# A change to a kernel

A Trainium2 kernel in raw Bass. Each change is traced through the code before it is run; then its result is given, and at the end why.

## The inputs

From the reference program:

~~~python
kernel_name = 'mk_sandwich_d2_jaxref_r4_7f4602'
~~~

The reference program's inputs, by name, type and shape:

~~~text
L0_attn_x: float32 [8, 512, 256]
L0_attn_ln1_w: float32 [256]
L0_attn_ln1_b: float32 [256]
L0_attn_Wqk: float32 [64, 256]
L0_attn_bqk: float32 [64]
L0_attn_Wv: float32 [512, 256]
L0_attn_bv: float32 [512]
L0_attn_Wg: float32 [512, 256]
L0_attn_bg: float32 [512]
L0_attn_Wo: float32 [256, 512]
L0_attn_bo: float32 [256]
L0_attn_ln2_w: float32 [256]
L0_attn_ln2_b: float32 [256]
L0_attn_gamma: float32 [4, 64]
L0_attn_beta: float32 [4, 64]
L0_attn_pos_emb: float32 [65]
L0_ffn_W_r: float32 [256, 256]
L0_ffn_W_k: float32 [256, 256]
L0_ffn_W_v: float32 [256, 256]
L0_ffn_mu_r: float32 [256]
L0_ffn_mu_k: float32 [256]
L1_attn_w_qkv: float32 [768, 256]
L1_attn_wq_map: float32 [16, 16]
L1_attn_bq_map: float32 [16]
L1_attn_wk_map: float32 [16, 16]
L1_attn_bk_map: float32 [16]
L1_attn_w_out: float32 [256, 256]
L1_ffn_wg: float32 [256, 8]
L1_ffn_w1: float32 [8, 256, 512]
L1_ffn_w3: float32 [8, 256, 512]
L1_ffn_w2: float32 [8, 512, 256]
~~~

## The kernel

This version passes the check below. Parts that the changes do not touch are left out, as marked.

~~~python
import numpy as np
from contextlib import ExitStack
import concourse.bass as bass
from concourse import mybir
F32 = mybir.dt.float32
F32R = mybir.dt.float32r
BF16 = mybir.dt.bfloat16
I32 = mybir.dt.int32
ALU = mybir.AluOpType
ACT = mybir.ActivationFunctionType
AX = mybir.AxisListType
B, T, D = 8, 512, 256
P = 128
TT = T // P
# ... lines 15 to 24 left out
NE, CAP, HID = 8, 1024, 512
class Steps:
# ... lines 27 to 31 left out
    def did(self, ins):
        ins.then_inc(self.sem, 1)
        self.count += 1
# ... lines 35 to 39 left out
    def loop(self, lo, hi, body, per):
        first = self.count
        with self.eng.Fori(lo, hi) as i:
            self.reg, self.per, self.lo = i, per, lo
            body(i)
        assert self.count - first == per, (self.count - first, per)
        self.reg, self.count = None, first + per * (hi - lo)
def tile_of(x, b, t):
    return x[:, bass.ds(b * (TT * D) + t * D, D)]
def batch_of(x, b):
    return x[:, bass.ds(b * (TT * D), TT * D)]
class Norm:
# ... lines 52 to 64 left out
    def stats(self, nc, steps, tiles, var_ready, twice=False, minus=False):
        for t in range(len(tiles)):
            steps.did(nc.vector.bn_stats(self.st[:, t, :], tiles[t]))
        steps.settle()
        steps.did(nc.vector.tensor_tensor(self.dif[:, :], self.st[:, :, 1], self.st[:, :, 4], ALU.subtract))
        steps.did(nc.vector.tensor_tensor(self.sum[:, :], self.st[:, :, 1], self.st[:, :, 4], ALU.add))
        steps.did(nc.vector.tensor_tensor(self.cv[:, :], self.st[:, :, 2], self.st[:, :, 5], ALU.add))
        steps.settle()
        steps.did(nc.vector.tensor_tensor(self.sq[:, :], self.dif[:, :], self.dif[:, :], ALU.mult))
        steps.did(nc.vector.tensor_scalar(self.mean[:, :], self.sum[:, :], -0.5 if minus else 0.5, None, ALU.mult))
        steps.settle()
        steps.did(nc.vector.scalar_tensor_tensor(out=self.v[:, :], in0=self.sq[:, :], scalar=D / 4.0,
                                                 in1=self.cv[:, :], op0=ALU.mult, op1=ALU.add))
        steps.settle()
        a, e = (1 + EPS, EPS * EPS) if twice else (1.0, EPS)
        nc.vector.tensor_scalar(self.var[:, :], self.v[:, :], a / D, e, ALU.mult, ALU.add).then_inc(var_ready, 1)
    STATS_STEPS = TT + 6
    def root(self, pool, rstd_ready):
        pool.tensor_tensor(self.rstd[:, :], self.var[:, :], self.mhalf[:, :], ALU.pow).then_inc(rstd_ready, 1)
    def root_shift(self, pool, rstd_ready, at, shift_ready):
        self.root(pool, rstd_ready)
        pool.wait_ge(rstd_ready, at)
# ... lines 87 to 89 left out
    def apply(self, nc, out, in_, t):
        return nc.vector.tensor_scalar(out, in_, self.mean[:, t:t + 1], self.rstd[:, t:t + 1],
                                       ALU.subtract, ALU.mult)
def gau_layer(nc, s, w):
    x, nm, bank, ident = s.x, s.norm, s.bank, s.ident
    with ExitStack() as ctx:
# ... lines 96 to 129 left out
        zn = sb("zn", [P, TT, D])
# ... lines 131 to 137 left out
        var_ready, rstd_ready = sem("var_ready"), sem("rstd_ready")
# ... lines 139 to 148 left out
        def _(sp):
            sp.dma_start(batch_of(x, 0), w["x"][0]).then_inc(x_first, 16)
# ... lines 151 to 162 left out
            for b in range(1, B):
                sp.dma_start(batch_of(x, b), w["x"][b]).then_inc(x_rest, 16)
            sp.wait_ge(dve_step, Norm.STATS_STEPS + 3)
            sp.dma_start(rel_dram, rel_row[0, :]).then_inc(rel_out, 16)
            sp.wait_ge(rel_out, 16)
            for g in range(2):
                sp.dma_start(rel_flip[g * GROUP:(g + 1) * GROUP, :],
                             bass.AP(tensor=rel_dram.tensor, offset=0, ap=[[1, GROUP], [1, GROUP]])).then_inc(rel_in, 16)
        W_EARLY, W_LATE, W_ROWS = 16 * 7, 16 * 5, 16 * 6
        @block.gpsimd
        def _(pool):
            pool.memset(nm.mhalf[:, :], -0.5).then_inc(fill, 1)
            pool.memset(s.norm2.mhalf[:, :], -0.5).then_inc(fill, 1)
# ... lines 176 to 178 left out
            pool.wait_ge(var_ready, 1)
            nm.root(pool, rstd_ready)
            def rest(b, at):
                pool.wait_ge(var_ready, at)
                nm.root(pool, rstd_ready)
                pool.wait_ge(zn_ready, TT * b + TT)
                pool.tensor_tensor(wz[:, :, :], zn[:, :, :], ln2[:, 0:1, :].to_broadcast([P, TT, D]), ALU.mult)\
                    .then_inc(wz_ready, 1)
                pool.wait_ge(var_ready, at + 1)
                nm.root(pool, rstd_ready)
            def body(b, first=False, last=False):
                for j in (1, 0):
                    pool.wait_ge(lin_ready, 2 * b + 2 - j)
                    pool.tensor_tensor(lcos[:, j, :], lin[:, j, :], cos[:, :], ALU.mult).then_inc(lcos_ready, 1)
                if not first:
                    rest(b - 1, 3 * b)
                if not last:
                    pool.wait_ge(var_ready, 3 * b + 2)
                    nm.root(pool, rstd_ready)
            body(0, first=True)
            with pool.Fori(1, B - 1) as b:
# ... lines 200 to 203 left out
        def _(act):
# ... lines 205 to 218 left out
            def body(b, last=False):
                act.wait_ge(qk_done, b + 1)
                nc.scalar.activation(sT[:, :], bank[2][:, :], ACT.Silu, bias=bqk[:, :]).then_inc(s_ready, 1)
                for t in range(TT):
                    act.wait_ge(v_biased, TT * b + t + 1)
                    nc.scalar.activation(v[:, t, :], v[:, t, :], ACT.Silu).then_inc(v_ready, 1)
                for e in range(EC):
                    if e == 3:
                        act.wait_ge(kv_done, b + 1)
                        nc.scalar.activation(kv[QK:P, :], bank[7][QK:P, :], ACT.Copy, scale=1.0 / T).then_inc(kv_ready, 1)
                    if e == 2:
                        act.wait_ge(kT_done, b + 1)
                        nc.scalar.activation(k_tok[:, :, :], bank[7][:, :].rearrange("p (t n) -> p t n", t=TT),
                                             ACT.Copy).then_inc(k_ready, 1)
                    act.wait_ge(g_done, EC * b + e + 1)
                    nc.scalar.activation(gT[:, e, :], bank[5 + e % 2][:, :], ACT.Silu, bias=bg[:, e:e + 1])\
                        .then_inc(g_ready, 1)
                if not last:
                    move_xn(b + 1)
            nc.scalar.preload_act_table(ACT.Silu)
            move_xn(0)
            with act.Fori(0, B - 1) as b:
# ... lines 241 to 243 left out
        def _(dve):
            steps = s.steps.on(dve)
            def front_stats(b):
                nm.stats(nc, steps, [tile_of(x, b, t) for t in range(TT)], var_ready, twice=True)
            def front_norm(b, at):
                dve.wait_ge(rstd_ready, at)
                for t in range(TT):
                    nm.apply(nc, z[:, t * D:(t + 1) * D], tile_of(x, b, t), t).then_inc(z_ready, 1)
            def rest_stats(b):
                dve.wait_ge(y_moved, TT // 2 * (b + 1))
                nm.stats(nc, steps, [y[:, t, :] for t in range(TT)], var_ready)
            def rest_norm(at):
                dve.wait_ge(rstd_ready, at)
                for t in range(TT):
                    nm.apply(nc, zn[:, t, :], y[:, t, :], t).then_inc(zn_ready, 1)
            def rest_affine(b):
                dve.wait_ge(wz_ready, b + 1)
                steps.did(nc.vector.tensor_tensor(y[:, :, :], wz[:, :, :], ln2[:, 1:2, :].to_broadcast([P, TT, D]), ALU.add))
                steps.settle()
                nm.stats(nc, steps, [y[:, t, :] for t in range(TT)], var_ready)
            def rest_add(b, at):
                dve.wait_ge(rstd_ready, at)
                for t in range(TT):
                    steps.did(nm.apply(nc, zn[:, t, :], y[:, t, :], t))
                steps.settle()
                steps.did(nc.vector.tensor_tensor(batch_of(x, b), batch_of(x, b),
                                                  zn[:, :, :].rearrange("p t c -> p (t c)"), ALU.add))
            REST = 2 * Norm.STATS_STEPS + TT + 2
            def body(b, first=False, last=False):
                dve.wait_ge(s_ready, b + 1)
                for j in (1, 0):
                    nc.vector.tensor_scalar(lin[:, j, :], sT[:, :], gamma[:, j:j + 1], beta[:, j:j + 1],
                                            ALU.mult, ALU.add).then_inc(lin_ready, 1)
                for t in range(TT):
                    dve.wait_ge(v_done, TT * b + t + 1)
                    nc.vector.tensor_tensor(v[:, t, :], bank[5 + t % 2][:, :], bv_row[:, :], ALU.add)\
# ... lines 280 to 287 left out
                for i, j in enumerate((1, 0)):
                    dve.wait_ge(lcos_ready, 2 * b + i + 1)
                    nc.vector.tensor_tensor(rope[:, j, :], lcos[:, j, :], lsin[:, j, :], ALU.add).then_inc(rope_ready, 1)
# ... lines 291 to 295 left out
                for g in range(2):
                    rows = slice(g * GROUP, (g + 1) * GROUP)
                    steps.did(nc.vector.scalar_tensor_tensor(
                        out=sim[rows, :, :], in0=bank[2][rows, :].rearrange("p (t i) -> p t i", t=TT)[:, :, rows],
                        scalar=1.0 / GROUP, in1=rel[rows, :, :].to_broadcast([GROUP, TT, GROUP]), op0=ALU.mult, op1=ALU.add))
# ... lines 301 to 315 left out
                for i in range(TT // 2):
                    dve.wait_ge(y_done, TT // 2 * b + i + 1)
                    nc.vector.tensor_tensor(y[:, 2 * i:2 * i + 2, :], bank[5 + i][:, :].rearrange("p (t c) -> p t c", t=2),
                                            bo_row[:, :].rearrange("p (a c) -> p a c", a=1).to_broadcast([P, 2, D]),
                                            ALU.add).then_inc(y_moved, 1)
            BODY = 4 + Norm.STATS_STEPS + REST
# ... lines 322 to 335 left out
            steps.loop(1, B - 1, body, BODY)
# ... lines 337 to 342 left out
        def _(pe):
# ... lines 344 to 419 left out
            with pe.Fori(0, B - 1) as b:
                body(b)
            body(B - 1, final=True)
def mix_layer(nc, s, w):
    x, nm, nm2, bank, ident = s.x, s.norm, s.norm2, s.bank, s.ident
    with ExitStack() as ctx:
# ... lines 426 to 437 left out
        zn = sb("zn", [P, TT, D])
        w_in, fill = sem("w_in"), sem("fill")
        var_ready, rstd_ready = sem("var_ready"), sem("rstd_ready")
# ... lines 441 to 455 left out
        def _(pool):
            pool.memset(zT[:, :, 0:1], 0.0).then_inc(fill, 1)
            pool.wait_ge(fill, 1)
            def root_z(b):
                pool.wait_ge(var_ready, b + 1)
                nm.root(pool, rstd_ready)
            def body(b, last=False):
                if not last:
                    root_z(b + 1)
                for m in range(KC):
                    pool.wait_ge(k_ready, KC * b + m + 1)
                    pool.tensor_tensor(kaT[:, m, :], kT[:, m, :], kT[:, m, :], ALU.mult).then_inc(ka_ready, 1)
                pool.wait_ge(yvar_ready, b + 1)
                nm2.root_shift(pool, yrstd_ready, b + 1, yshift_ready)
            root_z(0)
            with pool.Fori(0, B - 1) as b:
# ... lines 472 to 474 left out
        def _(act):
# ... lines 476 to 479 left out
            def body(b, first=False, last=False):
                if not first:
                    norm_y(b - 1)
                for m in range(KC):
                    act.wait_ge(k_done, KC * b + m + 1)
                    nc.scalar.activation(kT[:, m, :], bank[2 + m][:, :], ACT.Relu).then_inc(k_ready, 1)
                for i in range(TT // 2):
                    act.wait_ge(r_done, TT // 2 * b + i + 1)
                    if not first:
                        act.wait_ge(y_ready, TT // 2 * b)
                    nc.scalar.activation(r[:, 2 * i:2 * i + 2, :], bank[4 + i][:, :].rearrange("p (t c) -> p t c", t=2),
                                         ACT.Sigmoid).then_inc(r_ready, 1)
                if not last:
                    move_zT(b + 1)
            def norm_y(b):
                act.wait_ge(yshift_ready, b + 1)
                for t in range(TT):
                    nm2.scaled(nc, zn[:, t, :], y[:, t, :], t).then_inc(zn_ready, 1)
# ... lines 498 to 500 left out
            with act.Fori(1, B - 1) as b:
# ... lines 502 to 505 left out
        def _(dve):
            steps = s.steps.on(dve)
            def front_stats(b):
                nm.stats(nc, steps, [tile_of(x, b, t) for t in range(TT)], var_ready)
            def front_norm(b):
                dve.wait_ge(rstd_ready, b + 1)
                for t in range(TT):
                    nm.apply(nc, z[:, t * D:(t + 1) * D], tile_of(x, b, t), t).then_inc(z_ready, 1)
            def shift(b):
# ... lines 515 to 518 left out
                for i, (dst, ready) in enumerate(((xkT, xk_ready), (xrT, xr_ready))):
                    for k in range(KC):
                        nc.vector.scalar_tensor_tensor(out=dst[:, k, :], in0=dT[:, k, :], scalar=mu[:, 1 - i, k:k + 1],
                                                       in1=zT[:, k, 0:T], op0=ALU.mult, op1=ALU.add).then_inc(ready, 1)
            def gate(b):
# ... lines 524 to 529 left out
                nm2.stats(nc, steps, [y[:, t, :] for t in range(TT)], yvar_ready, minus=True)
            def rest(b):
                dve.wait_ge(zn_ready, TT * b + TT)
                nc.vector.tensor_tensor(batch_of(x, b), batch_of(x, b),
                                        zn[:, :, :].rearrange("p t c -> p (t c)"), ALU.add).then_inc(sum_ready, 1)
            def body(b, first=False, last=False):
                if not last:
                    front_stats(b + 1)
                    front_norm(b + 1)
                if not first:
                    rest(b - 1)
                if not last:
                    shift(b + 1)
                gate(b)
# ... lines 544 to 549 left out
            steps.loop(1, B - 1, body, KC + 2 * Norm.STATS_STEPS)
# ... lines 551 to 553 left out
        def _(pe):
# ... lines 555 to 561 left out
            def body(b, first=False, last=False):
                pe.wait_ge(xk_ready, KC * b + KC)
                for m in range(KC):
                    for k in range(KC):
                        mm = nc.tensor.matmul(bank[2 + m][:, :], wk[:, k, m * P:(m + 1) * P], xkT[:, k, :],
                                              start=k == 0, stop=k == KC - 1)
                    mm.then_inc(k_done, 1)
                pe.wait_ge(xr_ready, KC * b + KC)
                for t in range(TT):
                    for k in range(KC):
                        mm = nc.tensor.matmul(bank[4 + t // 2][:, (t % 2) * D:(t % 2 + 1) * D],
                                              xrT[:, k, t * P:(t + 1) * P], wr[:, k, :], start=k == 0, stop=k == KC - 1)
                    if t % 2:
                        mm.then_inc(r_done, 1)
                if not last:
                    trans_z(b + 1)
                pe.wait_ge(ka_ready, KC * b + KC)
                if not first:
                    pe.wait_ge(y_ready, TT // 2 * b)
                for t in range(TT):
                    for m in range(KC):
                        mm = nc.tensor.matmul(bank[6 + t // 2][:, (t % 2) * D:(t % 2 + 1) * D],
                                              kaT[:, m, t * P:(t + 1) * P], wv[:, m, :], start=m == 0, stop=m == KC - 1)
                    if t % 2:
                        mm.then_inc(kv_done, 1)
# ... lines 587 to 589 left out
            with pe.Fori(1, B - 1) as b:
                body(b)
            body(B - 1, last=True)
def hedgehog_layer(nc, s, w):
    x, nm, bank, ident = s.x, s.norm, s.bank, s.ident
    NF = 2 * HEADS * 2 * HD
    QW = NF // 2
    with ExitStack() as ctx:
# ... lines 598 to 621 left out
        zn = sb("zn", [P, TT, D])
# ... lines 623 to 625 left out
        var_ready, rstd_ready = sem("var_ready"), sem("rstd_ready")
# ... lines 627 to 650 left out
        def _(pool):
# ... lines 652 to 655 left out
            pool.wait_ge(var_ready, 1)
            nm.root(pool, rstd_ready)
# ... lines 658 to 664 left out
            def body(b, first=False, last=False):
                for t in range(TT):
                    g = TT * b + t
                    if not (last and t == TT - 1):
                        args(g + 1)
                    for i in range(HPC // 2):
                        pool.wait_ge(odd_moved, HPC // 2 * g + i + 1)
                        pool.tensor_tensor(att[:, 2 * i + 1, :, :], att[:, 2 * i + 1, :, :],
                                           causal[:, :, :].to_broadcast([P, FC, P]), ALU.mult).then_inc(odd_ready, 1)
                    if t == 0 and not last:
                        pool.wait_ge(var_ready, 2 * b + (2 if first else 1))
                        nm.root(pool, rstd_ready)
                    if t == 1 and not first:
                        pool.wait_ge(var_ready, 2 * b + (1 if last else 2))
                        nm.root(pool, rstd_ready)
            args(0)
            body(0, first=True)
            with pool.Fori(1, B - 1) as b:
                body(b)
            body(B - 1, last=True)
            pool.wait_ge(var_ready, 2 * B)
            nm.root(pool, rstd_ready)
        @block.scalar
        def _(act):
# ... lines 689 to 711 left out
            def body(b, first=False, last=False):
                for t in range(TT):
                    g = TT * b + t
                    nxt = not (last and t == TT - 1)
                    if not (first and t < 2):
                        move_o(g - 2, (t - 2) % TT, b)
                    for i, dst in enumerate((qT, kT)):
                        act.wait_ge(fT_done, 2 * g + i + 1)
                        copy(dst[:, :], bank[i][:, :], fT_ready)
                    if nxt:
                        move_v(g + 1, (t + 1) % 2)
                    for i in range(HPC // 2):
                        act.wait_ge(sc_done, HPC * g + 2 * i + 2)
                        copy(att[:, 2 * i + 1, :, :], bank[5][:, :].rearrange("p (c i) -> p c i", c=FC), odd_moved)
                        if i == 0 and nxt:
                            exps(g + 1)
                    if t == 2 and not last:
                        move_zT(b + 1)
                    move_yu(g)
                    if not (first and t == 0):
                        move_yT(g - 1)
# ... lines 733 to 740 left out
            with act.Fori(1, B - 1) as b:
# ... lines 742 to 747 left out
        def _(dve):
            steps = s.steps.on(dve)
            def front_stats(b):
                nm.stats(nc, steps, [tile_of(x, b, t) for t in range(TT)], var_ready)
            def front_norm(b, at):
                dve.wait_ge(rstd_ready, at)
                for t in range(TT):
                    nm.apply(nc, z[:, t * D:(t + 1) * D], tile_of(x, b, t), t).then_inc(z_ready, 1)
            def rest_stats(b):
                dve.wait_ge(o_ready, TT * b + TT)
                nm.stats(nc, steps, [o[:, t, :] for t in range(TT)], var_ready)
            def rest_norm(b, at):
                dve.wait_ge(rstd_ready, at)
                for t in range(TT):
                    nm.apply(nc, zn[:, t, :], o[:, t, :], t).then_inc(o_read, 1)
            def rest_add(b):
                dve.wait_ge(o_read, TT * b + TT)
                steps.did(nc.vector.tensor_tensor(batch_of(x, b), batch_of(x, b),
                                                  zn[:, :, :].rearrange("p t c -> p (t c)"), ALU.add))
            def project(g):
                dve.wait_ge(p_done, g + 1)
                nc.vector.tensor_tensor(p[:, :, :].rearrange("p (m h) e -> p m h e", m=2),
                                        bank[2][:, :].rearrange("p (m h e) -> p m h e", m=2, h=HEADS),
                                        bias[:, :, :, :].to_broadcast([P, 2, HEADS, HD]), ALU.add).then_inc(p_ready, 1)
# ... lines 772 to 774 left out
            def softmax(g, par):
                dve.wait_ge(exp_ready, g + 1)
                e = ex[:, :, :, :].rearrange("p h s e -> p (h s) e")
                steps.did(nc.vector.tensor_reduce(tot[:, :, 0], e, AX.X, ALU.add))
# ... lines 779 to 792 left out
            def body(b, first=False, last=False):
                for t in range(TT):
# ... lines 795 to 819 left out
                    for r in range(HPC):
                        rs, cs = slice(r * 2 * HD, (r + 1) * 2 * HD), slice(r * VW, (r + 1) * VW)
                        block_r = state[rs, :, r * 2 * HD:r * 2 * HD + VW]
                        if t < TT - 1:
                            nc.vector.tensor_tensor(block_r, block_r, b_st[rs, 0:HEADS * VW].rearrange(
                                "p (c n) -> p c n", c=FC)[:, :, cs], ALU.add).then_inc(st_ready, 1)
# ... lines 826 to 833 left out
            BODY = TT * 4 + 1 + 2 * Norm.STATS_STEPS
            dve.wait_ge(fill, 3)
            body(0, first=True)
            steps.loop(1, B - 1, body, BODY)
# ... lines 838 to 843 left out
        def _(pe):
# ... lines 845 to 956 left out
            with pe.Fori(1, B - 1) as b:
# ... lines 958 to 966 left out
BLK = CAP // P
BITS = 30
ROUNDS = BITS // 2
def route(nc, s, w):
    x, norms, bank, ident = s.x, (s.norm, s.norm2), s.bank, s.ident
    GE = G_TILES * NE
    with ExitStack() as ctx:
# ... lines 974 to 985 left out
        unit = sb("unit", [P, ROUNDS])
        next_cand = sb("next_cand", [P, ROUNDS * 3], I32)
# ... lines 988 to 990 left out
        inc, low, cand = sb("inc", [P, 1], I32), sb("low", [P, 1], I32), sb("cand", [P, 3], I32)
# ... lines 992 to 1009 left out
        pair = sb("pair", [P, NE, 2, BLK])
        w_in, c_in, fill = sem("w_in"), sem("c_in"), sem("fill")
        var_ready, rstd_ready, z_ready = sem("var_ready"), sem("rstd_ready"), sem("z_ready")
# ... lines 1013 to 1023 left out
        acc_rows = s.acc_dram.rearrange("(g p) c -> p g c", p=P)
        @block.sync
        def _(sp):
# ... lines 1027 to 1033 left out
            with sp.Fori(0, B // 2) as i:
                for par in range(2):
                    b = 2 * i + par
                    sp.wait_ge(z_ready, TT * b + TT)
                    sp.dma_start(z_rows[:, bass.ds(TT * b, TT), 0:D], z[:, par, :].rearrange("p (t c) -> p t c", t=TT))\
                        .then_inc(z_out[par], 16)
                    sp.dma_start(acc_rows[:, bass.ds(TT * b, TT), :], zeros[:, :].rearrange("p (t c) -> p t c", t=TT))\
# ... lines 1041 to 1048 left out
        def _(pool):
            pool.memset(zeros[:, :], 0.0).then_inc(fill, 1)
            with pool.Fori(0, B // 2) as i:
                for par in range(2):
                    pool.wait_ge(var_ready, 2 * i + par + 1)
                    norms[par].root(pool, rstd_ready)
# ... lines 1055 to 1063 left out
        def _(act):
            nc.scalar.preload_act_table(ACT.Exp)
            with act.Fori(0, B) as b:
# ... lines 1067 to 1077 left out
                nc.scalar.activation(hot_lo[:, e % 2, G_TILES - LATE:G_TILES, :], off[:, e % 2, :, :], ACT.Relu,
                                     bias=1.0, scale=-1.0).then_inc(hot_late, 1)
        @block.vector
        def _(dve):
            steps = s.steps.on(dve)
            def stats(b, par):
                norms[par].stats(nc, steps, [tile_of(x, b, t) for t in range(TT)], var_ready)
            def norm(i, par):
                b = 2 * i + par
                dve.wait_ge(rstd_ready, b + 1)
                dve.wait_ge(z_out[par], 16 * i)
                dve.wait_ge(zT_done, 2 * KC * i)
                for t in range(TT):
                    norms[par].apply(nc, z[:, par, t * D:(t + 1) * D], tile_of(x, b, t), t).then_inc(z_ready, 1)
            def norm_pair(i, last=False):
                stats(2 * i + 1, 1)
                norm(i, 0)
                if not last:
                    stats(2 * i + 2, 0)
                norm(i, 1)
            stats(0, 0)
            steps.loop(0, B // 2 - 1, norm_pair, 2 * Norm.STATS_STEPS)
            norm_pair(B // 2 - 1, last=True)
            logits = bank[2][:, 0:GE].rearrange("p (g e) -> p g e", e=NE)
            wide = [P, G_TILES, NE]
            dve.wait_ge(logits_done, B)
            steps.did(nc.vector.tensor_reduce(top[:, :, 0], logits, AX.X, ALU.max))
            steps.settle()
            nc.vector.tensor_tensor(score[:, :, :], logits, top[:, :, :].to_broadcast(wide), ALU.subtract).then_inc(shifted, 1)
            dve.wait_ge(exp_ready, 1)
            steps.did(nc.vector.tensor_reduce(esum[:, :, 0], score[:, :, :], AX.X, ALU.add))
            steps.settle()
            steps.did(nc.vector.reciprocal(rsum[:, :, :], esum[:, :, :]))
            steps.settle()
            nc.vector.tensor_tensor(score[:, :, :], score[:, :, :], rsum[:, :, :].to_broadcast(wide), ALU.mult)\
                .then_inc(score_ready, 1)
            dve.wait_ge(score_ready, 1)
# ... lines 1115 to 1120 stand in the diff
            steps.did(nc.vector.tensor_copy(cols[:, :], bank[0][:, 0:2 * P]))
            steps.settle()
            def search(i):
# ... lines 1124 to 1129 stand in the diff
                steps.settle()
                steps.did(nc.vector.tensor_tensor(inc[:, :], hits[:, :], unit[:, bass.ds(i, 1)], ALU.mult))
                steps.settle()
                steps.did(nc.vector.scalar_tensor_tensor(out=cand[:, :], in0=next_cand[:, bass.ds(3 * i, 3)],
# ... lines 1134 to 1141 stand in the diff
            tall = [P, NE, G_TILES]
            edge = bank[1][:, 0:NE].rearrange("p (e a) -> p e a", a=1).to_broadcast(tall)
            steps.did(nc.vector.tensor_tensor(flag[:, :, :], by_exp[:, :, :], edge, ALU.is_gt))
            nc.vector.tensor_tensor(take[:, :, :], by_exp[:, :, :], edge, ALU.is_equal).then_inc(flags_ready, 1)
            steps.settle()
            with nc.allow_low_precision(reason="counts up to 32 are exact in bfloat16"):
                nc.vector.tensor_reduce(above[:, :], flag[:, :, :], AX.X, ALU.add).then_inc(aside_ready, 1)
            dve.wait_ge(aside_done, 3)
            steps.did(nc.vector.tensor_scalar(need[:, :, 0], bank[3][:, NE:2 * NE], -1.0, float(CAP), ALU.mult, ALU.add))
            def ranks(n, out):
                dve.wait_ge(ranks_done, n)
                steps.did(nc.vector.tensor_copy(total[:, :], bank[5][:, 0:GE]))
                steps.settle()
                steps.did(nc.vector.tensor_tensor_scan(upto[:, :], carry_on[:, :], total[:, :], 0.0, ALU.mult, ALU.add))
                steps.settle()
                steps.did(nc.vector.tensor_tensor(upto[:, :], upto[:, :], total[:, :], ALU.subtract))
                steps.settle()
                steps.did(nc.vector.tensor_tensor(out, bank[4][:, 0:GE], upto[:, :], ALU.add))
                steps.settle()
            ranks(1, rank[:, :])
            steps.did(nc.vector.tensor_tensor(chosen[:, :, :], rank[:, :].rearrange("p (e g) -> p e g", e=NE),
                                              need[:, :, :].to_broadcast(tall), ALU.is_lt))
            steps.settle()
            steps.did(nc.vector.tensor_tensor(take[:, :, :], chosen[:, :, :], take[:, :, :], ALU.mult))
            steps.settle()
            nc.vector.tensor_tensor(chosen[:, :, :], flag[:, :, :], take[:, :, :], ALU.add).then_inc(flags_ready, 1)
            ranks(2, slot[:, :])
            steps.did(nc.vector.tensor_scalar(lo_i[:, :], slot[:, :], P - 1, None, ALU.bitwise_and))
            steps.did(nc.vector.tensor_scalar(hi_i[:, :], slot[:, :], P.bit_length() - 1, None, ALU.logical_shift_right))
            steps.settle()
            nc.vector.scalar_tensor_tensor(out=lo[:, :], in0=lo_i[:, :], scalar=1.0,
                                           in1=chosen[:, :, :].rearrange("p e g -> p (e g)"),
                                           op0=ALU.add, op1=ALU.mult).then_inc(lo_ready, 1)
            steps.did(nc.vector.tensor_copy(hi[:, :, 0], hi_i[:, :]))
            steps.settle()
            steps.did(nc.vector.tensor_tensor(hot_hi[:, :, :], hi[:, :, :].to_broadcast([P, GE, BLK]),
                                              hi_row[:, :, :].to_broadcast([P, GE, BLK]), ALU.is_equal))
# ... lines 1179 to 1183 left out
            with dve.Fori(0, NE // 2) as i:
                for par in range(2):
                    for g in range(G_TILES - LATE):
                        if g == 0:
                            dve.wait_ge(hot_used[par], i)
                        hot = nc.vector.tensor_scalar(hot_lo[:, par, g, :], lo_row[:, :],
                                                      lo[:, bass.ds((2 * i + par) * G_TILES + g, 1)], None, ALU.is_equal)
# ... lines 1191 to 1194 left out
            steps.did(nc.vector.tensor_copy(pair[:, :, :, :], bank[6][:, 0:NE * 2 * BLK]
                                            .rearrange("p (e a h) -> p e a h", e=NE, a=2)))
            steps.settle()
            steps.did(nc.vector.scalar_tensor_tensor(out=s.token[:, :, :], in0=pair[:, :, 0, :], scalar=float(P),
                                                     in1=pair[:, :, 1, :], op0=ALU.mult, op1=ALU.add))
            steps.settle()
        @block.tensor
        def _(pe):
            pe.wait_ge(w_in, 16)
            with pe.Fori(0, B // 2) as i:
                for par in range(2):
# ... lines 1206 to 1213 left out
                    for t in range(TT):
                        for k in range(KC):
                            last = nc.tensor.matmul(bank[2][:, bass.ds((TT * b + t) * NE, NE)], zT[:, k, t * P:(t + 1) * P],
# ... lines 1217 to 1225 left out
            with pe.Fori(0, ROUNDS) as i:
# ... lines 1227 to 1239 left out
            flat = number[:, :, :, :].rearrange("p n a h -> p (n a h)")
            with pe.Fori(0, NE // 2) as i:
                for par in range(2):
                    for g in range(G_TILES):
# ... lines 1244 to 1247 left out
                        last = nc.tensor.matmul(bank[6][:, bass.ds((2 * i + par) * W, W)], hot_lo[:, par, g, :],
                                                flat[:, bass.ds(((2 * i + par) * G_TILES + g) * W, W)],
                                                start=g == 0, stop=g == G_TILES - 1)
                    last.then_inc(hot_used[par], 1)
def experts(nc, s, w):
# ... lines 1253 to 1255 left out
    with ExitStack() as ctx:
# ... lines 1257 to 1281 left out
        def each(eng, body):
            with eng.Fori(0, NE // 2 - 1) as i:
# ... lines 1284 to 1288 left out
        def _(sp):
            def load(e):
                for at, src in ((W1, w["w1"]), (W3, w["w3"]), (W2, w["w2"])):
                    n = src.shape[2]
                    sp.dma_start(raw[:, at:at + KC * HID].rearrange("p (k n) -> p k n", n=n),
                                 src[bass.ds(e, 1), :, :].rearrange("a (k p) n -> p (a k) n", p=P)).then_inc(w_in, 16)
            load(0)
            with sp.Fori(1, NE) as e:
                sp.wait_ge(wl_ready, WC * e)
                load(e)
        @block.gpsimd
        def _(pool):
            TICKS = 3 + NO
            def wait_ahead(sem, value, e, n):
                pool.wait_ge(ticked, TICKS * e + n)
                pool.wait_ge(sem, value)
                pool.tensor_tensor(tick[:, :], nil[:, :], nil[:, :], ALU.add).then_inc(ticked, 1)
            def gather(e, par, i):
                for j in range(BLK):
                    pool.indirect_dma_start(got[:, par, j, :], None, s.z_dram, bass.IndirectOffsetOnAxis(
# ... lines 1309 to 1314 left out
            def body(e, par, i, last):
                if not last:
                    wait_ahead(rT_done, NT * e + NT, e, 0)
                    wait_ahead(mine_ready, e + 2, e, 1)
                    gather(e + 1, 1 - par, i)
                    split(e + 1, 1 - par)
                n = 0 if last else 2
                wait_ahead(added, ADDS * e, e, n)
                for j in range(BLK):
                    if j % 2 == 0:
                        wait_ahead(o_ready, NO * e + j // 2 + 1, e, n + 1 + j // 2)
                    pool.indirect_dma_start(s.acc_dram, bass.IndirectOffsetOnAxis(ap=mine[par][:, j:j + 1], axis=0),
                                            o[:, j, :], None, compute_op=ALU.add).then_inc(added, 16)
# ... lines 1328 to 1353 left out
            def body(e, par, i, last):
                for q in range(NH):
                    act.wait_ge(h1_done, NH * e + q + 1)
                    nc.scalar.activation(gate[:, q % 2, :], bank[2 + q % 2][:, :], ACT.Silu).then_inc(gate_ready, 1)
                    if q > 0:
                        high(e, q - 1)
                    if not last and q >= NH - WC:
                        if q == NH - WC:
                            act.wait_ge(w_in, 48 * (e + 2))
                        split(e + 1, 1 - par, q - (NH - WC))
                high(e, NH - 1)
                move_o(e, 0)
                if not last:
                    move_rT(e + 1)
                move_o(e, 1)
# ... lines 1369 to 1375 left out
        def _(dve):
            def name(e, par):
                nc.vector.tensor_scalar(mine[par][:, :], s.token[:, bass.ds(e, 1), :].rearrange("p a h -> p (a h)"),
                                        0.0, None, ALU.add).then_inc(mine_ready, 1)
            def scale(e, par, i):
                dve.wait_ge(gathered[par], ADDS * (i + 1))
                for j in range(BLK):
                    row = got[:, par, :, :].rearrange("p b c -> p (b c)")
                    nc.vector.tensor_scalar(got[:, par, j, 0:D], got[:, par, j, 0:D], row[:, bass.ds(j * ZW + D + e, 1)],
                                            None, ALU.mult).then_inc(scaled, 1)
            def low(e, q):
# ... lines 1387 to 1395 left out
            def body(e, par, i, last):
                for q in range(NH):
                    if q == HC and not last:
                        dve.wait_ge(added, ADDS * e)
                        name(e + 1, 1 - par)
                    dve.wait_ge(h3_done, NH * e + q + 1)
                    dve.wait_ge(gate_ready, NH * e + q + 1)
                    if q > 1:
                        dve.wait_ge(hl_ready, NH * e + q - 1)
                    nc.vector.tensor_tensor(h[:, q % 2, :], bank[4 + q % 2][:, :], gate[:, q % 2, :], ALU.mult)\
                        .then_inc(h_ready, 1)
                    if q > 0:
                        low(e, q - 1)
                low(e, NH - 1)
                if not last:
                    scale(e + 1, 1 - par, i + par)
                    low_rT(e + 1)
# ... lines 1413 to 1417 left out
        def _(pe):
# ... lines 1419 to 1423 left out
                        last = nc.tensor.transpose(bank[n][:, j * P:(j + 1) * P],
                                                   got[:, par, half * BLK // 2 + j, k * P:(k + 1) * P], ident[:, :])
                    last.then_inc(rT_done, 1)
            def product(out, stationary, moving, first, last):
                (sh, sl), (mh, ml) = stationary, moving
                nc.tensor.matmul(out, sl, mh, start=first, stop=False)
                nc.tensor.matmul(out, sh, ml, start=False, stop=False)
                return nc.tensor.matmul(out, sh, mh, start=False, stop=last)
            def out(e, par, half):
                for j in range(BLK // 2):
                    if j % 2 == 0:
                        pe.wait_ge(o_ready, NO * e + (j // 2 + 1 if half else 0))
                    for c in range(HC):
                        last = product(bank[6 + j // 2][:, (j % 2) * D:(j % 2 + 1) * D],
                                       [a[:, half, c, j * P:(j + 1) * P] for a in (hh, hl)],
                                       [a[:, par, W2 + c * D:W2 + (c + 1) * D] for a in (wh, wl)], c == 0, c == HC - 1)
                    if j % 2:
                        last.then_inc(o_done, 1)
            def body(e, par, i, last):
                pe.wait_ge(wl_ready, WC * (e + 1))
                pe.wait_ge(rl_ready, NT * e + NT)
                for q in range(NH):
                    half, c = q // HC, q % HC
                    for at, b0, done, free in ((W1, 2, h1_done, gate_ready), (W3, 4, h3_done, h_ready)):
                        pe.wait_ge(free, NH * e + max(q - 1, 0))
                        for k in range(KC):
                            col = at + k * HID + c * P
                            mm = product(bank[b0 + q % 2][:, :], [a[:, par, col:col + P] for a in (wh, wl)],
                                         [a[:, k, half * T:(half + 1) * T] for a in (rh, rl)], k == 0, k == KC - 1)
                        mm.then_inc(done, 1)
                pe.wait_ge(hl_ready, NH * e + HC)
                out(e, par, 0)
                if not last:
                    pe.wait_ge(gate_ready, NH * e + NH)
                    trans(e + 1, 1 - par)
                pe.wait_ge(hl_ready, NH * e + NH)
                out(e, par, 1)
# ... lines 1461 to 1467 stand in the diff
        y = sb("y", [P, 2, TT, D])
        zn = sb("zn", [P, 2, TT, D])
        y_in, x_out = [sem("y_in0"), sem("y_in1")], [sem("x_out0"), sem("x_out1")]
        var_ready, rstd_ready, y_read, x_ready = (sem(n) for n in ("var_ready", "rstd_ready", "y_read", "x_ready"))
        block = ctx.enter_context(nc.Block())
        acc_rows = s.acc_dram.rearrange("(g p) c -> p g c", p=P)
# ... lines 1474 to 1483 stand in the diff
                for par in range(2):
                    act.wait_ge(x_ready, 2 * i + par + 1)
                    act.dma_start(out_rows[:, bass.ds(TT * (2 * i + par), TT), :], zn[:, par, :, :]).then_inc(x_out[par], 16)
            act.wait_ge(x_out[0], 16 * B // 2)
# ... lines 1488 to 1512 stand in the diff
    w = dict(ins)
    pos = np.arange(T, dtype=np.float32)
    freq = (np.float32(10000.0) ** (-np.arange(QK // 2, dtype=np.float32) / np.float32(QK // 2))).astype(np.float32)
    angle = (pos[:, None] * freq[None, :]).astype(np.float32)
    turn = np.zeros((P, P), np.float32)
    for i in range(P):
        if i % QK < QK // 2:
            turn[i + QK // 2, i] = -1.0
        else:
            turn[i - QK // 2, i] = 1.0
    for name, a in (("ident", np.eye(P)), ("turn", turn), ("cos", np.tile(np.cos(angle).T, (4, 1))),
                    ("sin", np.tile(np.sin(angle).T, (4, 1))), ("causal", np.triu(np.ones((P, P)))),
                    ("hi_row", np.tile(np.arange(BLK), (P, 1))),
                    ("tile_no", np.tile(np.arange(G_TILES), (P, NE))), ("lane_no", np.arange(P)[:, None]),
                    ("carry_on", np.tile(np.arange(G_TILES) > 0, (P, NE))),
                    ("unit", np.tile(4.0 ** np.arange(ROUNDS - 1, -1, -1), (P, 1)))):
        w[name] = nc.inline_tensor(np.ascontiguousarray(a, dtype=np.float32), "const_" + name).ap()
    half = mybir.dt.np(BF16)
    for name, a, dt in (("ones", np.ones((P, P)), half), ("below", np.triu(np.ones((P, P)), 1), half),
                        ("lo_row", np.tile(np.arange(1, P + 1), (P, 1)), half),
                        ("same", np.tile(np.eye(NE), (P // NE, P // NE)), half),
                        ("next_cand", np.tile(((4 ** np.arange(ROUNDS - 1, -1, -1) // 4)[:, None]
                                               * np.arange(1, 4)).reshape(-1), (P, 1)), np.int32)):
        w[name] = nc.inline_tensor(np.ascontiguousarray(a.astype(dt)), "const_" + name).ap()
    with ExitStack() as ctx:
        s = Shared()
        sb = lambda n, shape, d=F32: ctx.enter_context(nc.sbuf_tensor(n, shape, d))
        s.x = sb("x", [P, B * TT * D])
        s.ident = sb("ident", [P, P])
        s.token = sb("token", [P, NE, BLK])
        s.z_dram = nc.dram_tensor("z_dram", (NTOK, ZW), F32, kind="Internal").ap()
        s.acc_dram = nc.dram_tensor("acc_dram", (NTOK, D), F32, kind="Internal").ap()
        s.steps = Steps(ctx.enter_context(nc.semaphore("dve_step")))
        s.norm, s.norm2 = Norm(sb), Norm(sb, "_2")
        s.bank = [ctx.enter_context(nc.psum_tensor(f"bank{i}", [P, 512], F32)) for i in range(8)]
        gau_layer(nc, s, w)
# ... lines 1549 to 1585 left out
~~~

## The check

Each version is built for the chip and then run in the instruction-level simulator with its race detector on. The run must end, and the outputs must be finite and agree with the reference within bounds. A version can fail by a data race, a semaphore race, a deadlock, NaN or inf, wrong values, a read of memory that it has not written, or a refusal by the build. The simulator fills memory that was never written with NaN and refuses most reads of bytes that still belong to an earlier tile. The race detector takes semaphore waits and drains, with what follows from them, as order. Queue order serves between TensorE's matmuls and transposes, except in the row-tile case below; on another engine it does not order a compute instruction's write after an earlier compute instruction's read, whatever the distance. It also counts as data races, when nothing orders them, two engines on one PSUM bank and 32-partition quadrant, reads included; two matmuls from different row tiles of one tiling mode into one bank and quadrant; and two Pool instructions in which different Q7 cores both read or both write the same 16 partitions, the cores being counted from each operand's start partition. A wait on an engine's compute instruction covers its earlier compute instructions. Most reads of SBUF or PSUM bytes last written under another tensor's name are refused, padding included.

## Change 1, to the kernel above

~~~diff
--- before.py
+++ after.py
@@ -1115,6 +1115,7 @@
             steps.did(nc.vector.tensor_copy(by_exp[:, :, :], score[:, :, :].rearrange("p g e -> p e g")))
             dve.wait_ge(c_in, C_IN)
             steps.did(nc.vector.memset(low[:, :], 0))
+            steps.did(nc.vector.memset(inc[:, :], 0))
             for j in range(3):
                 steps.did(nc.vector.memset(cand[:, j:j + 1], (j + 1) << (BITS - 2)))
             dve.wait_ge(aside_done, 1)
@@ -1124,6 +1125,7 @@
                 for j in range(3):
                     nc.vector.tensor_scalar(met[:, j, :], cols[:, :], cand[:, j:j + 1].bitcast(F32), None, ALU.is_ge, ALU.add,
                                             accum_out=part[:, j:j + 1]).then_inc(part_ready, 1)
+                steps.did(nc.vector.tensor_tensor(low[:, :], low[:, :], inc[:, :], ALU.bitwise_or))
                 dve.wait_ge(count_done, i + 1)
                 steps.did(nc.vector.tensor_scalar(hit[:, :], bank[3][:, 0:3], float(CAP), None, ALU.is_ge, ALU.add,
                                                   accum_out=hits[:, :]))
@@ -1134,8 +1136,9 @@
                                                          scalar=low[:, :], in1=inc[:, :].to_broadcast([P, 3]),
                                                          op0=ALU.bitwise_or, op1=ALU.bitwise_or))
                 steps.settle()
-                steps.did(nc.vector.tensor_tensor(low[:, :], low[:, :], inc[:, :], ALU.bitwise_or))
-            steps.loop(0, ROUNDS, search, 4)
+            UNROLL = 3
+            steps.loop(0, ROUNDS // UNROLL, lambda i: [search(UNROLL * i + k) for k in range(UNROLL)], 4 * UNROLL)
+            steps.did(nc.vector.tensor_tensor(low[:, :], low[:, :], inc[:, :], ALU.bitwise_or))
             steps.settle()
             nc.vector.tensor_copy(low_wide[:, :], low[:, :].bitcast(F32).to_broadcast([P, P])).then_inc(aside_ready, 1)
             dve.wait_ge(aside_done, 2)
@@ -1461,7 +1464,7 @@
             trans(0, 0)
             each(pe, body)
 def close(nc, s, w, out):
-    x, nm = s.x, s.norm
+    x, norms = s.x, (s.norm, s.norm2)
     with ExitStack() as ctx:
         sb = lambda n, shape, d=F32: ctx.enter_context(nc.sbuf_tensor("cl_" + n, shape, d))
         sem = lambda n: ctx.enter_context(nc.semaphore("cl_" + n))
@@ -1474,10 +1477,14 @@
         out_rows = out.rearrange("b (t p) c -> p (b t) c", p=P)
         @block.sync
         def _(sp):
-            with sp.Fori(0, B // 2) as i:
+            def load(i, par):
+                sp.dma_start(y[:, par, :, :], acc_rows[:, bass.ds(TT * (2 * i + par), TT), :]).then_inc(y_in[par], 16)
+            load(0, 0)
+            load(0, 1)
+            with sp.Fori(1, B // 2) as i:
                 for par in range(2):
-                    sp.wait_ge(y_read, TT * 2 * i)
-                    sp.dma_start(y[:, par, :, :], acc_rows[:, bass.ds(TT * (2 * i + par), TT), :]).then_inc(y_in[par], 16)
+                    sp.wait_ge(y_read, TT * (2 * i + par - 1))
+                    load(i, par)
         @block.scalar
         def _(act):
             with act.Fori(0, B // 2) as i:
@@ -1488,25 +1495,38 @@
             act.wait_ge(x_out[1], 16 * B // 2)
         @block.gpsimd
         def _(pool):
-            with pool.Fori(0, B) as b:
-                pool.wait_ge(var_ready, b + 1)
-                nm.root(pool, rstd_ready)
+            with pool.Fori(0, B // 2) as i:
+                for par in range(2):
+                    pool.wait_ge(var_ready, 2 * i + par + 1)
+                    norms[par].root(pool, rstd_ready)
         @block.vector
         def _(dve):
             steps = s.steps.on(dve)
-            def body(i):
-                for par in range(2):
-                    b = 2 * i + par
-                    dve.wait_ge(y_in[par], 16 * i + 16)
-                    nm.stats(nc, steps, [y[:, par, t, :] for t in range(TT)], var_ready)
-                    dve.wait_ge(x_out[par], 16 * i)
-                    dve.wait_ge(rstd_ready, b + 1)
-                    for t in range(TT):
-                        nm.apply(nc, zn[:, par, t, :], y[:, par, t, :], t).then_inc(y_read, 1)
-                    dve.wait_ge(y_read, TT * b + TT)
-                    flat = zn[:, par, :, :].rearrange("p t c -> p (t c)")
-                    nc.vector.tensor_tensor(flat, flat, batch_of(x, b), ALU.add).then_inc(x_ready, 1)
-            steps.loop(0, B // 2, body, 2 * Norm.STATS_STEPS)
+            def stats(i, par):
+                dve.wait_ge(y_in[par], 16 * i + 16)
+                norms[par].stats(nc, steps, [y[:, par, t, :] for t in range(TT)], var_ready)
+            def norm(i, par):
+                b = 2 * i + par
+                dve.wait_ge(x_out[par], 16 * i)
+                dve.wait_ge(rstd_ready, b + 1)
+                for t in range(TT):
+                    norms[par].apply(nc, zn[:, par, t, :], y[:, par, t, :], t).then_inc(y_read, 1)
+            def add(i, par):
+                b = 2 * i + par
+                dve.wait_ge(y_read, TT * b + TT)
+                flat = zn[:, par, :, :].rearrange("p t c -> p (t c)")
+                nc.vector.tensor_tensor(flat, flat, batch_of(x, b), ALU.add).then_inc(x_ready, 1)
+            def pair(i, last=False):
+                stats(i, 1)
+                norm(i, 0)
+                add(i, 0)
+                if not last:
+                    stats(i + 1, 0)
+                norm(i, 1)
+                add(i, 1)
+            stats(0, 0)
+            steps.loop(0, B // 2 - 1, pair, 2 * Norm.STATS_STEPS)
+            pair(B // 2 - 1, last=True)
 class Shared:
     pass
 def build(nc, ins, out):
~~~

### Trace

1. The diff in order.
- route, setup: a memset of `inc` ([P,1] int32) to 0 is added, on the vector engine, counted in `dve_step`.
- search, early: `low |= inc` now sits after the three `met` scans and before the `count_done` wait.
- search, end: the old trailing `low |= inc` goes. The loop becomes 5 trips of 3 rounds with 12 steps each, and one `low |= inc` follows it.
- close: `nm` becomes `norms = (s.norm, s.norm2)`.
- close, sync: loads of slots 0 and 1 are hoisted. The loop runs from 1 with wait `TT * (2 * i + par - 1)`.
- close, pool: the root alternates over `norms[par]`.
- close, vector: stats, norm and add are pipelined through `pair`, three looped trips and one final.

2. First added instruction: who orders `memset(inc)` before its first reader? It is counted by `steps.did`. Then come the `cand` memsets, the copy into `cols` and `steps.settle()`, all before `search`. The body of `settle` is left out; its use everywhere is a wait for the steps counted so far. The first `low |= inc` therefore sees 0 | 0. `inc` is declared int32 and written under its own name, so no unwritten bytes are read.

3. The value of `low`, by hand. The candidate line computes `next_cand | low | inc`.
- Round 0: `low` = 0|0, then `inc` = inc0, and `cand` = next | 0 | inc0.
- Round 1: `low` = inc0, `inc` = inc1, and `cand` = next | inc0 | inc1.
- Round 7: `low` holds inc0..inc6 when `cand` is formed with inc7.
- Round 14: `low` holds inc0..inc13, and the line after the loop adds inc14.

In the old order, `low` at the `cand` line also held exactly the earlier rounds. Values agree.

4. Hazards of the moved `low |= inc`. It writes `low`, which the previous round's `cand` instruction read, and reads `inc`, which that round wrote. The round ends with `cand` and then `steps.settle()`, so both are finished. Within the round, `inc` is rewritten by `hits * unit`; could that overtake the `low` instruction's read? Queue order would not serve on this engine. A `steps.settle()` stands after `hit` and before the `inc` line, and `low` was counted before `hit`, so that wait covers it. The same settle puts the new `low` before its read in `cand`. `cand` itself is rewritten after the scans that read it: they raise `part_ready`, and the `count_done` wait comes in the same round. The PE side of that handshake is left out but unchanged.

5. The loop count. `search` now has `low`, `hit`, `inc` and `cand`: 4 steps. Three calls give 12 = `4 * UNROLL`, so `assert self.count - first == per` holds. `ROUNDS` is 30 // 2 = 15, and 15 // 3 = 5 leaves no remainder. After the loop, the count grows by 60, the same as 4 * 15.

Indices: trip 0 gives rounds 0, 1, 2; trip 2 gives 6, 7, 8; trip 4 gives 12, 13, 14. `count_done` runs from 1 to 15, matching `pe.Fori(0, ROUNDS)`. The last `next_cand` slice is `ds(42, 3)`, inside 45 columns; `unit` at 14 is inside 15. Nested expressions such as `TT * (2 * i + par)` already appear elsewhere as register arithmetic.

6. The added last `low |= inc`. Before it stands the last round's settle; after it stands a `steps.settle()` ahead of the copy to `low_wide`. The operation and dtype match the removed line. Both neighbours are waited for.

7. Close, sync loop. Loading batch b = 2i+par overwrites the slot of batch b-2, so y_read must be at least 4(b-1).
- i=1: waits 4 and 8, that is norm of batches 0 and 1 done.
- i=2: 12 and 16.
- i=3: 20 and 24.

Each wait equals 4(b-1). Is `stats` on the slot also finished? It precedes `norm` on the same engine, and a wait on an engine's compute instruction covers its earlier compute instructions. The hoisted loads meet fresh slots; before, they waited for `y_read` of 0, which held nothing back. The acc rows they read were complete at that same point.

8. DMA counts. The Trainium skill's DMA page warns about two in-flight DMAs sharing one semaphore. `y_in[par]` has its second load only after y_read shows the previous batch was consumed, and that follows `wait_ge(y_in[par], 16 * i + 16)`. `x_out[par]` likewise: the next store follows `x_ready`, after `wait_ge(x_out[par], 16 * i)`. One is in flight at a time per semaphore.

9. Is there a deadlock in the pipelined order? Vector order is stats b0, then stats b1, norm b0, add b0, stats b2, norm b1, add b1, and so on.
- Stats b2 needs load(1,0), which needs y_read 4: norm b0 precedes it.
- Stats b3, in pair 1, needs y_read 8: norm b1 stands in pair 0.
- In pair 2, stats b6 needs 20: norm b4 precedes.
- Pair 3 runs stats b7 (y_read 24, norm b5 done), norm b6, add, norm b7, add.

var_ready rises in batch order 1..8, the pool answers in batch order, and `norm` waits for rstd_ready b+1. Every wait looks backwards.

10. Norm buffers across two batches. Pool reads `norms[0].var` of b0; stats b2 rewrites it after `dve.wait_ge(rstd_ready, 1)`. Pool rewrites `norms[0].rstd` for b2 on var_ready 3, raised by a vector instruction after norm b0's applies, which y_read waits have covered as well. Could stats b2 overwrite `mean` while norm b0 still reads it as a pointer scalar? `add(i, 0)` stands between, with `dve.wait_ge(y_read, TT * b + TT)`, here 4. For set 1 in the next pair, `add(i, 1)` waits for 8. This closes on printed waits rather than on queue order.

11. `st`, `dif` and `v` belong to one norm and are re-entered only after those waits. `norms[1].mhalf` is written by the pool's memset of `s.norm2.mhalf` in the first layer, and route already roots through the same pair.

12. `zn` slots. norm b2 writes `zn[:, 0]` after `x_out[0]` reaches 16, the store of b0. The apply-to-add read-modify-write is covered by y_read: add b1 waits for 8, with only norm b0 and b1 having incremented. The store waits for x_ready in the order of the adds: 1 for b0, 2 for b1. `pair` makes 20 steps (10 for `stats(i, 1)`, 10 for `stats(i + 1, 0)`), matching `2 * Norm.STATS_STEPS`. No `nm` remains in close.

13. Weighing. No fault is found in counts, values, ordering or operands. The riskiest new access is the rewrite of `norms[par].mean` by the next stats, closed by `dve.wait_ge(y_read, TT * b + TT)`. In route the delayed `low |= inc` is closed by the settle between `hit` and `inc`. What remains is the unprinted body of `settle`. The forecast is a pass.

Verdict before the run: it passes the check (chance of passing: 95 in 100).

### Result

The version passed the check.

## Why change 1 passed

A near version deadlocked:

~~~text
DeadlockException: Deadlock detected!
simulate(): machine quiescent with 10 timeline(s) still parked — deadlock:
  Core 0: DVE waits for SP, SP waits for DVE.
  The program has branches, so an instruction said to be still to come may never run.
  Core 0: DVE is stuck at I-7628 (BNStats, kernel.py:67): cl_y_in0 (Sem246) is 16 and must be >= 32. SP I-7481 (DMACopy, kernel.py:1483) adds 16 on each pass of its loop, and SP is stuck in that loop at I-7989.
[cut]
~~~

From that version to this one:

~~~diff
--- before.py
+++ after.py
@@ -1478,8 +1478,12 @@
         @block.sync
         def _(sp):
-            with sp.Fori(0, B // 2) as i:
+            def load(i, par):
+                sp.dma_start(y[:, par, :, :], acc_rows[:, bass.ds(TT * (2 * i + par), TT), :]).then_inc(y_in[par], 16)
+            load(0, 0)
+            load(0, 1)
+            with sp.Fori(1, B // 2) as i:
                 for par in range(2):
-                    sp.wait_ge(y_read, TT * 2 * i)
-                    sp.dma_start(y[:, par, :, :], acc_rows[:, bass.ds(TT * (2 * i + par), TT), :]).then_inc(y_in[par], 16)
+                    sp.wait_ge(y_read, TT * (2 * i + par - 1))
+                    load(i, par)
         @block.scalar
         def _(act):
~~~

The place most likely to break is the `close` handshake between the sync loads and the reordered vector work. `pair` now runs `stats(i + 1, 0)` before `norm(i, 1)`, so batch 2's load must not need batch 1's norm. The line that keeps it right is `sp.wait_ge(y_read, TT * (2 * i + par - 1))`: for i=1, par=0 it asks for 4, which `norm(0, 0)` supplies before `stats(1, 0)`. It still protects slot reuse, because 4 means batch 0 has been consumed.

The near version kept `sp.wait_ge(y_read, TT * 2 * i)`, which asks for 8 at i=1. Only `norm(0, 1)` takes the count from 4 to 8, and it stands after `stats(1, 0)` on the vector engine. That stats call waits `16 * i + 16` = 32 on `y_in[0]`. The message shows exactly that: `cl_y_in0` "is 16 and must be >= 32", DVE at a BNStats, SP stuck in its loop. The value SP waits for is not in the visible message; 8 follows from the code.

The kernel before the change had the same SP wait, but its `body` ran stats, norm and add of each batch in turn, so `norm` of batch 1 came before `stats` of batch 2. The deciding rule, that a wait must be met by an increment not itself behind that wait, follows from the code.

On a chip. No chip run of this version is shown, and a pass in the simulator leaves that open.

The trace in hindsight. The forecast was right. Steps 7 and 9 decided it: the waits 4 and 8, 12 and 16, 20 and 24 recount correctly, and each norm they need precedes the stats that needs the load. Step 2 and every later step that relies on `settle` rest on its unprinted body. Step 4 leaves the PE side of `count_done` unseen, and step 7's claim that the acc rows "were complete at that same point" rests on left-out code. The pass settles these for the simulator. Step 13 ranks the `mean` rewrite as riskiest; the near run points instead to the load wait that step 7 had already closed.

To carry over. When a vector loop is software-pipelined so that the next batch's stats precede the current batch's norm, recompute each load wait per slot and check that the norm it needs is issued before the stats that waits for that load.
